# A change to a kernel

A Trainium2 kernel in Tile for eight cores. Each change is traced through the code before it is run; then its result is given, and at the end why.

## The inputs

From the reference program:

~~~python
kernel_name = 'mk_xattn_ffn_d1_seqx_r4_1f0990'
~~~

The reference program's inputs, by name, type and shape, before any split over the cores:

~~~text
x: bfloat16 [16, 256, 512]
ctx_2048: bfloat16 [16, 256, 512]
L0_xattn_Wq: bfloat16 [512, 512]
L0_xattn_bq: bfloat16 [512]
L0_xattn_Wk: bfloat16 [512, 512]
L0_xattn_bk: bfloat16 [512]
L0_xattn_Wv: bfloat16 [512, 512]
L0_xattn_bv: bfloat16 [512]
L0_xattn_Wo: bfloat16 [512, 512]
L0_xattn_bo: bfloat16 [512]
L0_ffn_gate_weight: bfloat16 [8, 512]
L0_ffn_gate_up_weights: bfloat16 [8, 704, 512]
L0_ffn_down_weights: bfloat16 [8, 512, 352]
L0_ffn_shared_gate_up: bfloat16 [1408, 512]
L0_ffn_shared_down: bfloat16 [512, 704]
~~~

## The kernel

This version passes the check below.

~~~python
import concourse.bass as bass
import concourse.tile as tile
from concourse import mybir
from concourse.masks import make_identity
BF = mybir.dt.bfloat16
F32 = mybir.dt.float32
U32 = mybir.dt.uint32
ALU = mybir.AluOpType
ACTF = mybir.ActivationFunctionType
AX = mybir.AxisListType
R8 = ("core_a", "core_b", "hbm")
GROUPS = [list(range(8))]
NEG = -1.0e30
CAP = 128
NS = 8 * CAP
def input_shard_spec():
    return {
        "x": (R8, None, None),
        "ctx_2048": (R8, None, None),
        "L0_ffn_gate_up_weights": (R8, None, None),
        "L0_ffn_down_weights": (R8, None, None),
        "L0_ffn_shared_gate_up": (R8, None),
        "L0_ffn_shared_down": (R8, None),
    }
def kernel(tc, ins, outs):
    nc = tc.nc
    out = outs[0]
    D = 512
    x_d = ins["x"][:, :, :].rearrange("a s d -> (a s) d").rearrange("(t p) d -> p t d", p=128)
    c_d = ins["ctx_2048"][:, :, :].rearrange("a s d -> (a s) d").rearrange("(t p) d -> p t d", p=128)
    xs = [nc.dram_tensor("xs_scratch%d" % b, [NS, D], BF) for b in range(2)]
    ys = [nc.dram_tensor("ys_scratch%d" % b, [NS, D], BF) for b in range(2)]
    from contextlib import ExitStack
    with ExitStack() as es:
        const = es.enter_context(tc.sbuf_pool(name="const", bufs=1))
        wts = es.enter_context(tc.sbuf_pool(name="wts", bufs=1))
        sml = es.enter_context(tc.sbuf_pool(name="sml", bufs=2))
        psp = es.enter_context(tc.psum_pool(name="ps", bufs=2))
        work_cm = tc.sbuf_pool(name="work", bufs=2)
        work = work_cm.__enter__()
        early_cm = tc.sbuf_pool(name="early", bufs=1)
        early = early_cm.__enter__()
        big_cm = tc.psum_pool(name="psbig", bufs=1)
        bigp = big_cm.__enter__()
        ident = const.tile([128, 128], BF, name="ident")
        make_identity(nc, ident[:])
        ctx_sb = wts.tile([128, 4, D], BF, name="ctx_sb", tag="cx")
        x_sb = wts.tile([128, 4, D], BF, name="x_sb", tag="xx")
        wn = {n: early.tile([128, 4, D], BF, name="wn_" + n, tag="wn", bufs=3) for n in "kqvo"}
        dn_w = early.tile([128, 4, D], BF, name="dn_n", tag="wn", bufs=3)
        dn_n = dn_w[:].rearrange("p a b -> p (a b)")[:, 0:4 * 352].rearrange("p (c f) -> p c f", c=4)
        wsrc = {n: ins["L0_xattn_W" + n][:, :].rearrange("(c p) d -> p c d", p=128) for n in "kvqo"}
        gu_n = wts.tile([128, 6, D], BF, name="gu_n", tag="gs")
        sgu_n = early.tile([128, 2, D], BF, name="sgu_n")
        sd_n = early.tile([64, 704], BF, name="sd_n")
        gw_n = early.tile([8, D], BF, name="gw_n")
        brow = early.tile([128, 3, D], BF, name="brow")
        bo_bc = early.tile([128, D], BF, name="bo_bc")
        nc.vector.memset(brow[:], 0.0)
        sgu_src = ins["L0_ffn_shared_gate_up"]
        gu_src = ins["L0_ffn_gate_up_weights"]
        nc.sync.dma_start(out=ctx_sb[:, 0:2], in_=c_d[:, 0:2])
        nc.scalar.dma_start(out=wn["k"][:], in_=wsrc["k"])
        nc.sync.dma_start(out=x_sb[:, 0:2], in_=x_d[:, 0:2])
        nc.scalar.dma_start(out=wn["q"][:], in_=wsrc["q"])
        for i, n in enumerate("kvq"):
            nc.sync.dma_start(out=brow[0:1, i, :], in_=ins["L0_xattn_b" + n][:].rearrange("(o d) -> o d", o=1))
        nc.sync.dma_start(out=wn["v"][:], in_=wsrc["v"])
        nc.sync.dma_start(out=ctx_sb[:, 2:4], in_=c_d[:, 2:4])
        nc.sync.dma_start(out=x_sb[:, 2:4], in_=x_d[:, 2:4])
        nc.sync.dma_start(out=sgu_n[:, 0, :], in_=sgu_src[0:128, :])
        nc.sync.dma_start(out=sgu_n[0:48, 1, :], in_=sgu_src[128:176, :])
        nc.sync.dma_start(out=gu_n[:, 0:5, :], in_=gu_src[0, 0:640, :].rearrange("(c p) d -> p c d", p=128))
        nc.sync.dma_start(out=gu_n[0:64, 5, :], in_=gu_src[0, 640:704, :])
        nc.sync.dma_start(out=bo_bc[:], in_=ins["L0_xattn_bo"][:].rearrange("(o d) -> o d", o=1).to_broadcast([128, D]))
        nc.sync.dma_start(out=sd_n[:], in_=ins["L0_ffn_shared_down"][:, :])
        nc.sync.dma_start(out=gw_n[:], in_=ins["L0_ffn_gate_weight"][:, :])
        nc.sync.dma_start(out=wn["o"][:], in_=wsrc["o"])
        nc.sync.dma_start(out=dn_n, in_=ins["L0_ffn_down_weights"][0, :, :].rearrange("(c p) f -> p c f", p=128))
        ones = const.tile([128, 128], BF, name="ones")
        nc.vector.memset(ones[:], 1.0)
        mhalf = const.tile([128, 2], F32, name="mhalf")
        nc.vector.memset(mhalf[:], -0.5)
        sel = const.tile([128, 4, 2, 16], BF, name="sel")
        nc.vector.memset(sel[:], 0.0)
        nc.gpsimd.affine_select(out=sel[:], in_=sel[:], pattern=[[0, 4], [-1, 2], [0, 16]],
                                compare_op=ALU.not_equal, fill=1.0, base=0, channel_multiplier=1)
        mneg = const.tile([128, 8, 2, 16], BF, name="mneg")
        nc.vector.memset(mneg[:], NEG)
        nc.gpsimd.affine_select(out=mneg[:], in_=mneg[:], pattern=[[0, 8], [-1, 2], [0, 16]],
                                compare_op=ALU.not_equal, fill=0.0, base=0, channel_multiplier=1)
        zrow = early.tile([128, D], BF, name="zrow")
        nc.vector.memset(zrow[:], 0.0)
        econst = const.tile([128, 2, 8], F32, name="econst")
        nc.vector.memset(econst[:], 2.718281828459045)
        upper = const.tile([128, 128], BF, name="upper")
        iota8 = const.tile([128, 8], F32, name="iota8")
        ebase = const.tile([128, 8], F32, name="ebase")
        def late_consts():
            nc.gpsimd.affine_select(out=upper[:], in_=ones[:], pattern=[[1, 128]],
                                    compare_op=ALU.is_gt, fill=0.0, base=0, channel_multiplier=-1)
            nc.gpsimd.iota(iota8[:], pattern=[[1, 8]], base=0, channel_multiplier=0, allow_small_or_imprecise_dtypes=True)
            nc.gpsimd.iota(ebase[:], pattern=[[CAP, 8]], base=0, channel_multiplier=0, allow_small_or_imprecise_dtypes=True)
        flip = [0]
        def evac(o, i):
            flip[0] ^= 1
            if flip[0]:
                nc.vector.tensor_copy(o, i)
            else:
                nc.scalar.copy(o, i)
        def ln_stats(src, nm):
            st = sml.tile([128, 2, 6], F32, name="st" + nm)
            mv = sml.tile([128, 2, 2], F32, name="mv" + nm)
            rs = sml.tile([128, 2], F32, name="rs" + nm)
            for t in range(2):
                nc.vector.bn_stats(st[:, t], src[:, t])
            for t in range(2):
                nc.vector.bn_aggr(mv[:, t], st[:, t])
            nc.vector.tensor_scalar(out=rs[:], in0=mv[:, :, 1], scalar1=1e-5, scalar2=None, op0=ALU.add)
            nc.gpsimd.tensor_tensor(out=rs[:], in0=rs[:], in1=mhalf[:], op=ALU.pow)
            return mv, rs
        def ln_norm(dst, src, mr):
            mv, rs = mr
            for t in range(2):
                nc.vector.tensor_scalar(out=dst[:, t], in0=src[:, t], scalar1=mv[:, t, 0:1], scalar2=rs[:, t:t + 1],
                                        op0=ALU.subtract, op1=ALU.mult)
        def tok_T(src, dst, b):
            tp = psp.tile([128, 4, 2, 128], BF, name="tp", tag="tp")
            for t in range(2):
                for c in range(4):
                    nc.tensor.transpose(tp[:, c, t, :], src[:, t, c * 128:(c + 1) * 128], ident[:])
            return tp
        def w_T(src, dst, act=False):
            for c2 in range(2):
                tp = psp.tile([128, 2, 4, 128], BF, name="tp", tag="tp")
                for c in range(2):
                    for r in range(4):
                        nc.tensor.transpose(tp[:, c, r, :], src[:, r, (c2 * 2 + c) * 128:(c2 * 2 + c + 1) * 128], ident[:])
                (nc.vector.tensor_copy if c2 and not act else nc.scalar.copy)(dst[:, c2 * 2:c2 * 2 + 2, :], tp[:].rearrange("p c r k -> p c (r k)"))
        ctxT = early.tile([128, 4, D], BF, name="ctxT")
        ctxV = {}
        wT = {n: early.tile([128, 4, D], BF, name="wT_" + n, tag="wT", bufs=3) for n in "kqvo"}
        xnT = early.tile([128, 4, D], BF, name="xnT")
        KT = early.tile([128, 4, D], BF, name="KT")
        QT = early.tile([128, 4, D], BF, name="QT")
        V2 = early.tile([128, 4, D], BF, name="V2")
        x1 = wts.tile([128, 4, D], F32, name="x1")
        xn = early.tile([128, 4, D], BF, name="xn")
        def project(n, lhs, bias_idx):
            p = psp.tile([128, D], F32, name="mm", tag="mm")
            for c in range(4):
                nc.tensor.matmul(p[:], lhsT=lhs(c), rhs=wT[n][:, c, :], start=(c == 0), stop=(c == 3 and bias_idx is None))
            if bias_idx is not None:
                nc.tensor.matmul(p[:], lhsT=ones[:], rhs=brow[:, bias_idx, :], start=False, stop=True)
            return p
        def do_K(t):
            p = project("k", lambda c: ctxT[:, c, t * 128:(t + 1) * 128], 0)
            s = work.tile([128, D], BF, name="k_sb", tag="pj", bufs=3)
            nc.scalar.copy(s[:], p[:])
            nc.vector.transpose(KT[:, t, :].rearrange("p (q h) -> p h q", h=16), s[:])
        def do_Q(t):
            p = project("q", lambda c: xnT[:, c, t * 128:(t + 1) * 128], 2)
            s = work.tile([128, D], BF, name="q_sb", tag="pj", bufs=3)
            nc.scalar.copy(s[:], p[:])
            nc.vector.transpose(QT[:, t, :].rearrange("p (q h) -> p h q", h=16), s[:])
        def do_V(t):
            return do_V2(t, do_V1(t))
        def do_V1(t):
            p = project("v", lambda c: ctxV[t // 2][:, c, (t % 2) * 128:(t % 2 + 1) * 128], 1)
            s = work.tile([128, D], BF, name="v_sb", tag="vsb", bufs=2)
            nc.scalar.copy(s[:], p[:])
            return s
        def do_V2(t, s):
            vt = work.tile([128, D], BF, name="vt", tag="pj", bufs=3)
            nc.vector.transpose(vt[:], s[:])
            nc.vector.transpose(V2[:, t, :], vt[:].rearrange("p (g b s) -> p b s g", g=16, s=2))
        def ctx_T(b):
            tp = tok_T(ctx_sb[:, 2 * b:2 * b + 2], None, b)
            nc.vector.tensor_copy(ctxT[:, :, b * 256:(b + 1) * 256], tp[:].rearrange("p c t k -> p c (t k)"))
            ctxV[b] = early.tile([128, 4, 256], BF, name="ctxV", tag="ctxV", bufs=2)
            for t in range(2):
                nc.scalar.copy(ctxV[b][:, :, t * 128:(t + 1) * 128].rearrange("p c (g j e) -> p c g j e", j=4, g=4),
                               tp[:, :, t, :].rearrange("p c (j g e) -> p c g j e", j=4, g=4))
        def xn_T(b):
            tp = tok_T(xn[:, 2 * b:2 * b + 2], None, b)
            nc.scalar.copy(xnT[:, :, b * 256:(b + 1) * 256], tp[:].rearrange("p c t k -> p c (t k)"))
        S = bigp.tile([128, 4, 2, 256], F32, name="big", tag="big", bufs=1)
        def scores(b):
            for j in range(4):
                nc.tensor.matmul(S[:, j, b, :], lhsT=sel[:].rearrange("p c s h -> p (c s h)"),
                                 rhs=mneg[:].rearrange("p b s g -> p (b s g)"), start=True, stop=False, skip_group_check=True)
            for tt in range(2):
                t = b * 2 + tt
                for i in range(4):
                    for c in range(4):
                        for j in range(4):
                            o = (8 * c + 2 * i) * 16
                            nc.tensor.matmul(S[32 * c:32 * c + 32, j, b, tt * 128 + i * 32: tt * 128 + i * 32 + 32],
                                             lhsT=QT[32 * j:32 * j + 32, t, o:o + 32], rhs=KT[32 * j:32 * j + 32, t, o:o + 32],
                                             start=False, stop=True, skip_group_check=True,
                                             tile_position=(32 * j, 32 * c))
        def softmax_a(b):
            Sv = S[:, :, b, :].rearrange("p j (b k) -> p j b k", k=32)
            mx = sml.tile([128, 4, 8], F32, name="mx")
            nc.vector.tensor_reduce(out=mx[:], in_=Sv, axis=AX.X, op=ALU.max)
            nc.vector.tensor_tensor(out=Sv, in0=Sv, in1=mx[:].unsqueeze(3).to_broadcast([128, 4, 8, 32]), op=ALU.subtract)
            ex = work.tile([128, 4, 8, 32], BF, name="ex", bufs=2)
            nc.scalar.activation(ex[:], Sv, ACTF.Exp)
            return ex
        def softmax_b(ex):
            sm = sml.tile([128, 4, 8], F32, name="sm")
            nc.vector.tensor_reduce(out=sm[:], in_=ex[:], axis=AX.X, op=ALU.add)
            nc.vector.reciprocal(sm[:], sm[:])
            nc.vector.tensor_tensor(out=ex[:], in0=ex[:], in1=sm[:].unsqueeze(3).to_broadcast([128, 4, 8, 32]), op=ALU.mult)
        def softmax_c(ex):
            wt_ = work.tile([128, 4, 8, 32], BF, name="wgtT", bufs=1)
            nc.vector.transpose(wt_[:].rearrange("p j b k -> p (j b k)"), ex[:].rearrange("p j b k -> p (j b k)"))
            return wt_
        def av(b, wt_):
            for tt in range(2):
                t = b * 2 + tt
                v2 = V2[:, t, :].rearrange("p (b d) -> p b d", d=32)
                for i in range(4):
                    for j in range(4):
                        for c in range(4):
                            ov = S[32 * j:32 * j + 32, c, b, tt * 128:(tt + 1) * 128].rearrange("p (h e) -> p e h", h=16)
                            nc.tensor.matmul(ov[:, 2 * i:2 * i + 2, :],
                                             lhsT=v2[32 * c:32 * c + 32, j * 4 + i, :],
                                             rhs=wt_[32 * c:32 * c + 32, j, tt * 4 + i, :],
                                             start=True, stop=True, skip_group_check=True,
                                             tile_position=(32 * c, 32 * j))
            osb = work.tile([128, 2, 16, 4, 8], BF, name="osb", bufs=1)
            at = work.tile([128, 2, D], BF, name="at", bufs=1)
            for tt in range(2):
                nc.scalar.copy(osb[:, tt].rearrange("p h c e -> p c h e"),
                                   S[:, :, b, tt * 128:(tt + 1) * 128].rearrange("p c (h e) -> p c h e", h=16))
                nc.vector.transpose(at[:, tt], osb[:, tt].rearrange("p h c e -> p (h c e)"))
            return at
        def at_T(b, at):
            tp = psp.tile([128, 4, 2, 128], BF, name="tp", tag="tp")
            for t in range(2):
                for c in range(4):
                    nc.tensor.transpose(tp[:, c, t, :], at[:, t, c * 128:(c + 1) * 128], ident[:])
            atT = work.tile([128, 4, 2, 128], BF, name="atT", bufs=1)
            nc.scalar.copy(atT[:], tp[:])
            return atT
        def o_proj(b, atT):
            for t in range(2):
                p = project("o", lambda c: atT[:, c, t, :], None)
                nc.vector.tensor_tensor(out=x1[:, 2 * b + t, :], in0=p[:], in1=x1[:, 2 * b + t, :], op=ALU.add)
            return ln_stats(x1[:, 2 * b:2 * b + 2, :], "b")
        def o_norm(b, mr):
            ln_norm(h2[:, 2 * b:2 * b + 2, :], x1[:, 2 * b:2 * b + 2, :], mr)
        def h2_T(b):
            tp = psp.tile([128, 4, 2, 128], BF, name="tp", tag="tp")
            for t in range(2):
                for c in range(4):
                    nc.tensor.transpose(tp[:, c, t, :], h2[:, 2 * b + t, c * 128:(c + 1) * 128], ident[:])
            nc.scalar.copy(h2T[:, :, b * 256:(b + 1) * 256], tp[:].rearrange("p c t k -> p c (t k)"))
        guT = early.tile([128, 4, 704], BF, name="guT")
        dnT = early.tile([128, 3, D], BF, name="dnT")
        sguT = early.tile([128, 4, 176], BF, name="sguT")
        sdT = early.tile([128, 6, 64], BF, name="sdT")
        nc.vector.memset(dnT[0:32, 2, :], 0.0)
        nc.vector.memset(sdT[0:64, 5, :], 0.0)
        gwT = wts.tile([128, 4, 8], BF, name="gwT")
        a_gu = wts.tile([128, 8, 4 * 704], BF, name="a_gu")
        a_dn = wts.tile([128, 8, 3 * D], BF, name="a_dn")
        a_sgu = wts.tile([128, 4, 1408], BF, name="a_sgu")
        a_sd = wts.tile([128, 8, 6 * 64], BF, name="a_sd")
        def sgu_T():
            tp = psp.tile([128, 4, 176], BF, name="tp", tag="tp")
            for c in range(4):
                nc.tensor.transpose(tp[:, c, 0:128], sgu_n[:, 0, c * 128:(c + 1) * 128], ident[:])
                nc.tensor.transpose(tp[:, c, 128:176], sgu_n[0:48, 1, c * 128:(c + 1) * 128], ident[0:48, 0:48])
            evac(sguT[:], tp[:])
        def gu_T():
            for c in range(4):
                tp = psp.tile([128, 704], BF, name="tp", tag="tp")
                for r in range(6):
                    pr = 128 if r < 5 else 64
                    nc.tensor.transpose(tp[:, r * 128:r * 128 + pr], gu_n[0:pr, r, c * 128:(c + 1) * 128], ident[0:pr, 0:pr])
                nc.scalar.copy(guT[:, c, :], tp[:])
        def dn_T():
            tp = psp.tile([128, 6, 64], BF, name="tp", tag="tp")
            for f in range(6):
                f0 = f * 128 if f < 5 else 576
                nc.tensor.transpose(tp[:, f, :], sd_n[:, f0:f0 + 128], ident[0:64, 0:64])
            nc.scalar.copy(sdT[:, 0:5, :], tp[:, 0:5, :])
            nc.scalar.copy(sdT[64:128, 5, :], tp[64:128, 5, :])
            for f, f0 in enumerate((0, 128, 224)):
                tp = psp.tile([128, 4, 128], BF, name="tp", tag="tp")
                for c in range(4):
                    nc.tensor.transpose(tp[:, c, :], dn_n[:, c, f0:f0 + 128], ident[:])
                tpv = tp[:].rearrange("p c k -> p (c k)")
                if f < 2:
                    nc.scalar.copy(dnT[:, f, :], tpv)
                else:
                    nc.scalar.copy(dnT[32:64, f, :], tpv[32:64])
                    nc.scalar.copy(dnT[64:128, f, :], tpv[64:128])
            tp = psp.tile([128, 4, 8], BF, name="tp", tag="tp")
            for c in range(4):
                nc.tensor.transpose(tp[:, c, :], gw_n[:, c * 128:(c + 1) * 128], ident[0:8, 0:8])
            nc.scalar.copy(gwT[:], tp[:])
        Mall = wts.tile([128, 4, 8], BF, name="Mall")
        idx_s = wts.tile([128, 8], U32, name="idx_s")
        idx_g = wts.tile([128, 8], U32, name="idx_g")
        wgt2 = wts.tile([128, 4, 2], F32, name="wgt2")
        lgs = wts.tile([128, 4, 8], F32, name="lgs")
        m8s = wts.tile([128, 4, 8], F32, name="m8s")
        okm = wts.tile([128, 4, 2], F32, name="okm")
        ohall = wts.tile([128, 4, 2, 8], F32, name="ohall")
        nmax = wts.tile([1, 2], F32, name="nmax")
        nmaxu = wts.tile([1, 1], U32, name="nmaxu")
        cntu = wts.tile([1, 2, 8], U32, name="cntu")
        last_dve = {}
        scat = [[], []]
        SYNC = mybir.DependencyInfo(mybir.DependencyClass.Sync, mybir.DependencyReason.DATA)
        def gating(b):
            ts_ = (2 * b, 2 * b + 1)
            lp = psp.tile([128, 2, 8], F32, name="mm", tag="mm")
            for k, t in enumerate(ts_):
                for c in range(4):
                    nc.tensor.matmul(lp[:, k, :], lhsT=h2T[:, c, t * 128:(t + 1) * 128], rhs=gwT[:, c, :], start=(c == 0), stop=(c == 3))
            lg = lgs[:, 2 * b:2 * b + 2, :]
            nc.vector.tensor_copy(lg, lp[:])
            ix = sml.tile([128, 2, 8], U32, name="ix")
            for k, t in enumerate(ts_):
                nc.vector.max(m8s[:, t, :], lgs[:, t, :])
            for k, t in enumerate(ts_):
                nc.vector.max_index(ix[:, k, :], m8s[:, t, :], lgs[:, t, :])
            ixf = sml.tile([128, 2, 2], F32, name="ixf")
            nc.vector.tensor_copy(ixf[:], ix[:, :, 0:2])
            oh = ohall[:, 2 * b:2 * b + 2]
            nc.vector.tensor_tensor(out=oh, in0=iota8[:].unsqueeze(1).unsqueeze(1).to_broadcast([128, 2, 2, 8]),
                                    in1=ixf[:].unsqueeze(3).to_broadcast([128, 2, 2, 8]), op=ALU.is_equal)
            nc.vector.tensor_tensor(out=Mall[:, 2 * b:2 * b + 2, :], in0=oh[:, :, 0, :], in1=oh[:, :, 1, :], op=ALU.add)
            return ixf
        def gating2(b, ixf):
            ts_ = (2 * b, 2 * b + 1)
            oh = ohall[:, 2 * b:2 * b + 2]
            rp = psp.tile([128, 3, 8], F32, name="mm", tag="mm")
            nc.tensor.matmul(rp[:, 0, :], lhsT=upper[:], rhs=Mall[:, 2 * b, :], start=True, stop=True)
            nc.tensor.matmul(rp[:, 1, :], lhsT=ones[:], rhs=Mall[:, 2 * b, :], start=True, stop=False)
            nc.tensor.matmul(rp[:, 1, :], lhsT=upper[:], rhs=Mall[:, 2 * b + 1, :], start=False, stop=True)
            nc.tensor.matmul(rp[:, 2, :], lhsT=ones[:], rhs=Mall[:, 2 * b, :], start=True, stop=False)
            nc.tensor.matmul(rp[:, 2, :], lhsT=ones[:], rhs=Mall[:, 2 * b + 1, :], start=False, stop=True)
            rk = sml.tile([128, 2, 8], F32, name="rk")
            nc.vector.tensor_tensor(out=rk[:], in0=rp[:, 0:2], in1=ebase[:].unsqueeze(1).to_broadcast([128, 2, 8]), op=ALU.add)
            cnt = sml.tile([1, 8], F32, name="cnt")
            nc.scalar.copy(cnt[:], rp[0:1, 2, :])
            pr = sml.tile([128, 2, 2, 8], F32, name="pr")
            nc.vector.tensor_tensor(out=pr[:], in0=oh, in1=rk[:].unsqueeze(2).to_broadcast([128, 2, 2, 8]), op=ALU.mult)
            sl = sml.tile([128, 2, 2], F32, name="sl")
            nc.vector.tensor_reduce(out=sl[:], in_=pr[:], axis=AX.X, op=ALU.add)
            r_ = sml.tile([128, 2, 2], F32, name="r_")
            nc.vector.scalar_tensor_tensor(out=r_[:], in0=ixf[:], scalar=-float(CAP), in1=sl[:], op0=ALU.mult, op1=ALU.add)
            ok = okm[:, 2 * b:2 * b + 2, :]
            nc.vector.tensor_scalar(out=ok, in0=r_[:], scalar1=float(CAP), scalar2=None, op0=ALU.is_lt)
            nc.vector.tensor_tensor(out=idx_g[:, 4 * b:4 * b + 4].rearrange("p (k a) -> p k a", a=2), in0=sl[:], in1=ok, op=ALU.mult)
            ov = sml.tile([128, 2, 2], F32, name="ov")
            nc.vector.tensor_scalar(out=ov[:], in0=r_[:], scalar1=float(CAP), scalar2=100000.0, op0=ALU.is_ge, op1=ALU.mult)
            nc.vector.tensor_tensor(out=idx_s[:, 4 * b:4 * b + 4].rearrange("p (k a) -> p k a", a=2), in0=sl[:], in1=ov[:], op=ALU.add)
            for k, t in enumerate(ts_):
                for a in range(2):
                    col = 2 * t + a
                    sc = nc.gpsimd.indirect_dma_start(out=xs[b][:, :], out_offset=bass.IndirectOffsetOnAxis(ap=idx_s[:, col:col + 1], axis=0),
                                                      in_=h2[:, t, :], in_offset=None, bounds_check=NS - 1, oob_is_err=False)
                    tc.add_manual_dep(sc.ins, zf[b].ins.name, SYNC, reason="zero rows first")
                    for p_ in scat[b]:
                        tc.declare_no_dep(sc.ins, p_.ins, reason="slots are distinct rows")
                    scat[b].append(sc)
            nc.vector.tensor_scalar(out=cntu[:, b, :], in0=cnt[:], scalar1=16.0, scalar2=float(CAP), op0=ALU.max, op1=ALU.min)
            nc.vector.tensor_reduce(out=nmax[:, b:b + 1], in_=cnt[:], axis=AX.X, op=ALU.max)
            if b == 1:
                nc.vector.tensor_tensor(out=nmaxu[:], in0=nmax[:, 0:1], in1=nmax[:, 1:2], op=ALU.max)
        def gate_w(b):
            ts2 = slice(2 * b, 2 * b + 2)
            wr = choice_weights(b)
            nc.vector.tensor_tensor(out=wgt2[:, ts2], in0=wr[:], in1=okm[:, ts2], op=ALU.mult)
        def choice_weights(b):
            ts2 = slice(2 * b, 2 * b + 2)
            ee = sml.tile([128, 2, 8], F32, name="ee")
            es_ = sml.tile([128, 2], F32, name="es")
            wr = sml.tile([128, 2, 2], F32, name="wr")
            nc.vector.tensor_tensor(out=ee[:], in0=m8s[:, ts2], in1=m8s[:, ts2, 0:1].to_broadcast([128, 2, 8]), op=ALU.subtract)
            nc.gpsimd.tensor_tensor(out=ee[:], in0=econst[:], in1=ee[:], op=ALU.pow)
            nc.vector.tensor_reduce(out=es_[:], in_=ee[:], axis=AX.X, op=ALU.add)
            nc.vector.reciprocal(es_[:], es_[:])
            nc.vector.tensor_tensor(out=wr[:], in0=ee[:, :, 0:2], in1=es_[:].unsqueeze(2).to_broadcast([128, 2, 2]), op=ALU.mult)
            return wr
        def overflow(b):
            ts2 = slice(2 * b, 2 * b + 2)
            wr = choice_weights(b)
            no = sml.tile([128, 2, 2], F32, name="no")
            nc.vector.tensor_scalar(out=no[:], in0=okm[:, ts2], scalar1=-1.0, scalar2=1.0, op0=ALU.mult, op1=ALU.add)
            nc.vector.tensor_tensor(out=no[:], in0=no[:], in1=wr[:], op=ALU.mult)
            w8 = sml.tile([128, 2, 2, 8], F32, name="w8")
            nc.vector.tensor_tensor(out=w8[:], in0=ohall[:, ts2], in1=no[:].unsqueeze(3).to_broadcast([128, 2, 2, 8]), op=ALU.mult)
            cw = sml.tile([128, 2, 8], F32, name="cw")
            nc.vector.tensor_tensor(out=cw[:], in0=w8[:, :, 0], in1=w8[:, :, 1], op=ALU.add)
            for e in range(8):
                ad = sml.tile([128, 3, 256], BF, name="ad")
                for i, f0 in enumerate((0, 128, 224)):
                    p = psp.tile([128, 2, 256], F32, name="mm", tag="mm")
                    for k in range(2):
                        for c in range(4):
                            nc.tensor.matmul(p[:, k, :], lhsT=a_gu[:, e, c * 704 + 352 * k + f0:c * 704 + 352 * k + f0 + 128],
                                             rhs=h2T[:, c, b * 256:(b + 1) * 256], start=(c == 0), stop=(c == 3))
                    sg = sml.tile([128, 256], BF, name="sg", tag="sg", bufs=3)
                    nc.scalar.activation(sg[:], p[:, 0, :], ACTF.Silu)
                    nc.vector.tensor_tensor(out=ad[:, i, :], in0=p[:, 1, :], in1=sg[:], op=ALU.mult)
                for k in range(2):
                    pd = psp.tile([128, D], F32, name="mm", tag="mm")
                    for i in range(3):
                        nc.tensor.matmul(pd[:], lhsT=ad[:, i, k * 128:(k + 1) * 128], rhs=a_dn[:, e, i * D:(i + 1) * D],
                                         start=(i == 0), stop=(i == 2))
                    t = 2 * b + k
                    nc.vector.scalar_tensor_tensor(out=x1[:, t, :], in0=pd[:], scalar=cw[:, k, e:e + 1], in1=x1[:, t, :],
                                                   op0=ALU.mult, op1=ALU.add)
        sch = (0, 128, 256, 384, 512, 576)
        def shared_gu(b, i0=0, i1=6):
            for i, f0 in enumerate(sch):
                if not i0 <= i < i1:
                    continue
                p = psp.tile([128, 2, 256], F32, name="mm", tag="mm")
                for k in range(2):
                    for c in range(4):
                        nc.tensor.matmul(p[:, k, :], lhsT=a_sgu[:, c, 704 * k + f0:704 * k + f0 + 128],
                                         rhs=h2T[:, c, b * 256:(b + 1) * 256], start=(c == 0), stop=(c == 3))
                sg = sml.tile([128, 256], BF, name="sg", tag="sg", bufs=3)
                nc.scalar.activation(sg[:], p[:, 0, :], ACTF.Silu)
                nc.vector.tensor_tensor(out=sact[:, i, b * 256:(b + 1) * 256], in0=p[:, 1, :], in1=sg[:], op=ALU.mult)
        EV = mybir.EngineType
        with tc.manual_schedule(engines={EV.DVE, EV.Activation, EV.PE, EV.Pool, EV.SP}), \
                tc.collective(replica_groups=GROUPS, shared_outs=[a_sgu[:], a_gu[:], a_sd[:], a_dn[:]], sems=4) as cc:
            ctx_T(0)
            w_T(wn["k"], wT["k"])
            mr = ln_stats(x_sb[:, 0:2], "a")
            do_K(0)
            ln_norm(xn[:, 0:2], x_sb[:, 0:2], mr)
            do_K(1)
            w_T(wn["q"], wT["q"])
            xn_T(0)
            late_consts()
            do_Q(0)
            do_Q(1)
            w_T(wn["v"], wT["v"])
            mr = ln_stats(x_sb[:, 2:4], "a")
            scores(0)
            sv0 = do_V1(0)
            ex0 = softmax_a(0)
            sv1 = do_V1(1)
            ln_norm(xn[:, 2:4], x_sb[:, 2:4], mr)
            do_V2(0, sv0)
            ctx_T(1)
            xn_T(1)
            softmax_b(ex0)
            wt0 = softmax_c(ex0)
            sgu_T()
            i0 = cc.remote_dma_broadcast_einops(a_sgu[:], sguT[:], remote_sem=cc.sems[0], repeat="R p c f -> S p c (R f)")
            do_V2(1, sv1)
            do_K(2)
            do_K(3)
            gu_T()
            i1 = cc.remote_dma_broadcast_einops(a_gu[:], guT[:].rearrange("p c f -> p (c f)"), remote_sem=cc.sems[1], repeat="R p f -> S p R f")
            do_Q(2)
            do_Q(3)
            at0 = av(0, wt0)
            w_T(wn["o"], wT["o"], act=True)
            sv2 = do_V1(2)
            scores(1)
            atT0 = at_T(0, at0)
            for t in range(4):
                nc.gpsimd.tensor_tensor(out=x1[:, t, :], in0=x_sb[:, t, :], in1=bo_bc[:], op=ALU.add)
            ex1 = softmax_a(1)
            mr0 = o_proj(0, atT0)
            sv3 = do_V1(3)
            dn_T()
            i2 = cc.remote_dma_broadcast_einops(a_dn[:], dnT[:].rearrange("p c f -> p (c f)"), remote_sem=cc.sems[2], repeat="R p f -> S p R f")
            i3 = cc.remote_dma_broadcast_einops(a_sd[:], sdT[:].rearrange("p c f -> p (c f)"), remote_sem=cc.sems[3], repeat="R p f -> S p R f")
            cc.wait_inc(cc.sems[0], i0, acquire=[a_sgu[:]])
            cc.wait_inc(cc.sems[1], i1, acquire=[a_gu[:]])
            cc.wait_inc(cc.sems[2], i2, acquire=[a_dn[:]])
            cc.wait_inc(cc.sems[3], i3, acquire=[a_sd[:]])
            h2 = wts.tile([128, 4, D], BF, name="h2", tag="xx")
            h2T = wts.tile([128, 4, D], BF, name="h2T", tag="cx")
            sact = wts.tile([128, 6, D], BF, name="sact", tag="gs")
            zf = []
            for b in range(2):
                zf.append(nc.sync.dma_start(out=xs[b][:, :].rearrange("(n p) d -> p n d", p=128), in_=zrow[:].unsqueeze(1).to_broadcast([128, NS // 128, D])))
            do_V2(2, sv2)
            o_norm(0, mr0)
            h2_T(0)
            softmax_b(ex1)
            do_V2(3, sv3)
            ixf0 = gating(0)
            wt1 = softmax_c(ex1)
            gating2(0, ixf0)
            at1 = av(1, wt1)
            shared_gu(0, 0, 2)
            atT1 = at_T(1, at1)
            shared_gu(0, 2, 3)
            mr1 = o_proj(1, atT1)
            shared_gu(0, 3, 5)
            o_norm(1, mr1)
            shared_gu(0, 5, 6)
            h2_T(1)
            ixf1 = gating(1)
            shared_gu(1, 0, 1)
            gating2(1, ixf1)
            shared_gu(1, 1, 6)
        n_big = nc.values_load(nmaxu[0:1, 0:1], min_val=0, max_val=256,
                               skip_runtime_bounds_check_because="a batch has 256 tokens, so no count is larger")
        with tc.If(n_big > CAP):
            overflow(0)
            overflow(1)
        big_cm.__exit__(None, None, None)
        early_cm.__exit__(None, None, None)
        work_cm.__exit__(None, None, None)
        late = es.enter_context(tc.tile_pool(name="late", bufs=1, reuse_waits="tile"))
        psf = es.enter_context(tc.tile_pool(name="psffn", bufs=2, space=bass.MemoryType.PSUM, reuse_waits="tile"))
        actR = late.tile([128, 3, NS], BF, name="actR")
        gup = [psf.tile([128, 2, 2, 128], F32, name="gu%d" % k, tag="gu%d" % k, bufs=1) for k in range(2)]
        for k in range(2):
            nc.vector.memset(gup[k][:], 0.0)
        def load_xg(b):
            xg = late.tile([128, 8, D], BF, name="xg", tag="xg", bufs=1)
            for g in range(2):
                ld = nc.sync.dma_start(out=xg[:, 4 * g:4 * g + 4, :], in_=xs[b][g * 512:(g + 1) * 512, :].rearrange("(n p) d -> p n d", p=128))
                for p_ in scat[b]:
                    tc.add_manual_dep(ld.ins, p_.ins.name, SYNC, reason="all rows are in place")
            return xg
        def xg_T(xg, xgT, pair):
            tp = psp.tile([128, 4, 2, 128], BF, name="tp", tag="tp")
            for k in range(2):
                for c in range(4):
                    nc.tensor.transpose(tp[:, c, k, :], xg[:, 2 * pair + k, c * 128:(c + 1) * 128], ident[:])
            evac(xgT[:, :, pair * 256:(pair + 1) * 256], tp[:].rearrange("p c t k -> p c (t k)"))
        def slot_shapes(b):
            _, n = nc.values_load_multi_w_load_instructions(cntu[0:1, b, :], engines=[EV.PE], min_val=16, max_val=CAP,
                                                            skip_runtime_bounds_check_because="counts are clamped to 16..CAP")
            sr = [nc.tensor.shape_register(8 * b + e) for e in range(8)]
            for e in range(8):
                nc.tensor.move_shape([sr[e]], [[(1, n[e])]])
            return sr
        def routed_gu(pair, xgT, sr):
            for i, f0 in enumerate((0, 128, 224)):
                p = gup[(pair * 3 + i) % 2]
                for k in range(2):
                    for q in range(2):
                        e = 2 * pair + q
                        for c in range(4):
                            nc.tensor.matmul(p[:, k, q, :].shape_from_register(sr[e]),
                                             lhsT=a_gu[:, e, c * 704 + 352 * k + f0:c * 704 + 352 * k + f0 + 128],
                                             rhs=xgT[:, c, e * CAP:(e + 1) * CAP].shape_from_register(sr[e]), start=(c == 0), stop=(c == 3))
                sg = sml.tile([128, 256], BF, name="sg", tag="sg", bufs=3)
                nc.scalar.activation(sg[:], p[:, 0].rearrange("p q n -> p (q n)"), ACTF.Silu)
                nc.vector.tensor_tensor(out=actR[:, i, pair * 256:(pair + 1) * 256], in0=p[:, 1].rearrange("p q n -> p (q n)"), in1=sg[:], op=ALU.mult)
        def routed_down(b, pair):
            yt = late.tile([128, 2, D], BF, name="yt", tag="yt", bufs=3)
            for q in range(2):
                e = 2 * pair + q
                pd = psf.tile([128, D], F32, name="pd", tag="pd")
                for i in range(3):
                    nc.tensor.matmul(pd[:], lhsT=actR[:, i, e * CAP:(e + 1) * CAP], rhs=a_dn[:, e, i * D:(i + 1) * D],
                                     start=(i == 0), stop=(i == 2))
                evac(yt[:, q, :], pd[:])
            nc.sync.dma_start(out=ys[b][pair * 256:(pair + 1) * 256, :].rearrange("(m p) d -> p m d", p=128), in_=yt[:])
        def routed(b, xg):
            xgT = late.tile([128, 4, NS], BF, name="xgT", tag="xgT", bufs=1)
            sr = slot_shapes(b)
            xg_T(xg, xgT, 0)
            xg_T(xg, xgT, 1)
            for pr_ in range(4):
                routed_gu(pr_, xgT, sr)
                if pr_ < 2:
                    xg_T(xg, xgT, pr_ + 2)
                if pr_:
                    routed_down(b, pr_ - 1)
            routed_down(b, 3)
        def gathers(b):
            gt = [late.tile([128, D], BF, name="gt%d" % k, tag="gt%d" % k, bufs=1) for k in range(4)]
            for k in range(4):
                nc.gpsimd.indirect_dma_start(out=gt[k][:], out_offset=None, in_=ys[b][:, :],
                                             in_offset=bass.IndirectOffsetOnAxis(ap=idx_g[:, 4 * b + k:4 * b + k + 1], axis=0),
                                             bounds_check=NS - 1, oob_is_err=False)
            return gt
        ob = [late.tile([128, D], BF, name="ob%d" % t) for t in range(4)]
        every = [late.tile([128, 8, D], BF, name="every%d" % t, tag="every%d" % t) for t in range(4)]
        o_d = out[:, :, :].rearrange("a s d -> (a s) d").rearrange("(r t p) d -> p r t d", r=8, p=128)
        def shared_down(b, gt):
            for k in range(2):
                t = 2 * b + k
                pd = psf.tile([128, D], F32, name="pd", tag="pd")
                for i in range(6):
                    nc.tensor.matmul(pd[:], lhsT=sact[:, i, t * 128:(t + 1) * 128], rhs=a_sd[:, :, i * 64:(i + 1) * 64], start=(i == 0), stop=(i == 5))
                nc.vector.tensor_tensor(out=x1[:, t, :], in0=pd[:], in1=x1[:, t, :], op=ALU.add)
        def combine(b, gt):
            for k in range(2):
                t = 2 * b + k
                nc.vector.scalar_tensor_tensor(out=x1[:, t, :], in0=gt[2 * k][:], scalar=wgt2[:, t, 0:1], in1=x1[:, t, :], op0=ALU.mult, op1=ALU.add)
                nc.vector.scalar_tensor_tensor(out=ob[t][:], in0=gt[2 * k + 1][:], scalar=wgt2[:, t, 1:2], in1=x1[:, t, :], op0=ALU.mult, op1=ALU.add)
        xg0 = load_xg(0)
        routed(0, xg0)
        shared_down(0, None)
        gt0 = gathers(0)
        xg1 = load_xg(1)
        with tc.collective(replica_groups=GROUPS, shared_outs=[e[:] for e in every], sems=4) as cc:
            def send(t):
                inc = cc.remote_dma_broadcast_einops(every[t][:], ob[t][:], remote_sem=cc.sems[t], repeat="R p f -> S p R f")
                cc.wait_inc(cc.sems[t], inc, acquire=[every[t][:]])
                nc.sync.dma_start(out=o_d[:, :, t, :], in_=every[t][:])
            gate_w(0)
            gate_w(1)
            combine(0, gt0)
            send(0)
            send(1)
            routed(1, xg1)
            shared_down(1, None)
            gt1 = gathers(1)
            combine(1, gt1)
            send(2)
            send(3)
~~~

## The check

Each version is built for the chip and then run in the instruction-level simulator with its race detector on. The run must end, and the outputs must be finite and agree with the reference within bounds. A version can fail by a data race, a semaphore race, a deadlock, NaN or inf, wrong values, a read of memory that it has not written, or a refusal by the build. The simulator fills memory that was never written with NaN and refuses most reads of bytes that still belong to an earlier tile. Tile gives a tile its slot at its first write; tiles of one tag take their slots in the order in which the code first writes them, while other ready work may be reordered; a deadlock over slots is found when the kernel is built.

## Change 1, to the kernel above

~~~diff
--- before.py
+++ after.py
@@ -42,6 +42,8 @@
         early = early_cm.__enter__()
         big_cm = tc.psum_pool(name="psbig", bufs=1)
         bigp = big_cm.__enter__()
+        ones = const.tile([128, 128], BF, name="ones")
+        nc.vector.memset(ones[:], 1.0)
         ident = const.tile([128, 128], BF, name="ident")
         make_identity(nc, ident[:])
         ctx_sb = wts.tile([128, 4, D], BF, name="ctx_sb", tag="cx")
@@ -77,8 +79,6 @@
         nc.sync.dma_start(out=gw_n[:], in_=ins["L0_ffn_gate_weight"][:, :])
         nc.sync.dma_start(out=wn["o"][:], in_=wsrc["o"])
         nc.sync.dma_start(out=dn_n, in_=ins["L0_ffn_down_weights"][0, :, :].rearrange("(c p) f -> p c f", p=128))
-        ones = const.tile([128, 128], BF, name="ones")
-        nc.vector.memset(ones[:], 1.0)
         mhalf = const.tile([128, 2], F32, name="mhalf")
         nc.vector.memset(mhalf[:], -0.5)
         sel = const.tile([128, 4, 2, 16], BF, name="sel")
@@ -273,7 +273,7 @@
             for c in range(4):
                 nc.tensor.transpose(tp[:, c, 0:128], sgu_n[:, 0, c * 128:(c + 1) * 128], ident[:])
                 nc.tensor.transpose(tp[:, c, 128:176], sgu_n[0:48, 1, c * 128:(c + 1) * 128], ident[0:48, 0:48])
-            evac(sguT[:], tp[:])
+            nc.scalar.copy(sguT[:], tp[:])
         def gu_T():
             for c in range(4):
                 tp = psp.tile([128, 704], BF, name="tp", tag="tp")
@@ -374,24 +374,26 @@
             nc.vector.tensor_reduce(out=nmax[:, b:b + 1], in_=cnt[:], axis=AX.X, op=ALU.max)
             if b == 1:
                 nc.vector.tensor_tensor(out=nmaxu[:], in0=nmax[:, 0:1], in1=nmax[:, 1:2], op=ALU.max)
-        def gate_w(b):
+        def gate_w(b, ee):
             ts2 = slice(2 * b, 2 * b + 2)
-            wr = choice_weights(b)
+            wr = choice_weights_b(ee)
             nc.vector.tensor_tensor(out=wgt2[:, ts2], in0=wr[:], in1=okm[:, ts2], op=ALU.mult)
-        def choice_weights(b):
+        def choice_weights_a(b, nm="ee"):
             ts2 = slice(2 * b, 2 * b + 2)
-            ee = sml.tile([128, 2, 8], F32, name="ee")
+            ee = sml.tile([128, 2, 8], F32, name=nm)
+            nc.vector.tensor_tensor(out=ee[:], in0=m8s[:, ts2], in1=m8s[:, ts2, 0:1].to_broadcast([128, 2, 8]), op=ALU.subtract)
+            nc.gpsimd.tensor_tensor(out=ee[:], in0=econst[:], in1=ee[:], op=ALU.pow)
+            return ee
+        def choice_weights_b(ee):
             es_ = sml.tile([128, 2], F32, name="es")
             wr = sml.tile([128, 2, 2], F32, name="wr")
-            nc.vector.tensor_tensor(out=ee[:], in0=m8s[:, ts2], in1=m8s[:, ts2, 0:1].to_broadcast([128, 2, 8]), op=ALU.subtract)
-            nc.gpsimd.tensor_tensor(out=ee[:], in0=econst[:], in1=ee[:], op=ALU.pow)
             nc.vector.tensor_reduce(out=es_[:], in_=ee[:], axis=AX.X, op=ALU.add)
             nc.vector.reciprocal(es_[:], es_[:])
             nc.vector.tensor_tensor(out=wr[:], in0=ee[:, :, 0:2], in1=es_[:].unsqueeze(2).to_broadcast([128, 2, 2]), op=ALU.mult)
             return wr
         def overflow(b):
             ts2 = slice(2 * b, 2 * b + 2)
-            wr = choice_weights(b)
+            wr = choice_weights_b(choice_weights_a(b, "eeo"))
             no = sml.tile([128, 2, 2], F32, name="no")
             nc.vector.tensor_scalar(out=no[:], in0=okm[:, ts2], scalar1=-1.0, scalar2=1.0, op0=ALU.mult, op1=ALU.add)
             nc.vector.tensor_tensor(out=no[:], in0=no[:], in1=wr[:], op=ALU.mult)
@@ -434,81 +436,86 @@
         EV = mybir.EngineType
         with tc.manual_schedule(engines={EV.DVE, EV.Activation, EV.PE, EV.Pool, EV.SP}), \
                 tc.collective(replica_groups=GROUPS, shared_outs=[a_sgu[:], a_gu[:], a_sd[:], a_dn[:]], sems=4) as cc:
+            warm = psp.tile([128, D], F32, name="mm", tag="mm")
+            for k in range(20):
+                nc.tensor.matmul(warm[:, 0:128], lhsT=ones[:], rhs=ones[:], start=True, stop=True)
             ctx_T(0)
+            mr = ln_stats(x_sb[:, 0:2], "a")
             w_T(wn["k"], wT["k"])
-            mr = ln_stats(x_sb[:, 0:2], "a")
+            ln_norm(xn[:, 0:2], x_sb[:, 0:2], mr)
             do_K(0)
-            ln_norm(xn[:, 0:2], x_sb[:, 0:2], mr)
             do_K(1)
+            xn_T(0)
             w_T(wn["q"], wT["q"])
-            xn_T(0)
             late_consts()
+            ctx_T(1)
+            mr = ln_stats(x_sb[:, 2:4], "a")
             do_Q(0)
             do_Q(1)
+            ln_norm(xn[:, 2:4], x_sb[:, 2:4], mr)
             w_T(wn["v"], wT["v"])
-            mr = ln_stats(x_sb[:, 2:4], "a")
             scores(0)
+            xn_T(1)
             sv0 = do_V1(0)
             ex0 = softmax_a(0)
             sv1 = do_V1(1)
-            ln_norm(xn[:, 2:4], x_sb[:, 2:4], mr)
             do_V2(0, sv0)
-            ctx_T(1)
-            xn_T(1)
             softmax_b(ex0)
             wt0 = softmax_c(ex0)
             sgu_T()
             i0 = cc.remote_dma_broadcast_einops(a_sgu[:], sguT[:], remote_sem=cc.sems[0], repeat="R p c f -> S p c (R f)")
+            gu_T()
+            i1 = cc.remote_dma_broadcast_einops(a_gu[:], guT[:].rearrange("p c f -> p (c f)"), remote_sem=cc.sems[1], repeat="R p f -> S p R f")
             do_V2(1, sv1)
             do_K(2)
             do_K(3)
-            gu_T()
-            i1 = cc.remote_dma_broadcast_einops(a_gu[:], guT[:].rearrange("p c f -> p (c f)"), remote_sem=cc.sems[1], repeat="R p f -> S p R f")
+            at0 = av(0, wt0)
+            for t in range(4):
+                nc.gpsimd.tensor_tensor(out=x1[:, t, :], in0=x_sb[:, t, :], in1=bo_bc[:], op=ALU.add)
             do_Q(2)
             do_Q(3)
-            at0 = av(0, wt0)
-            w_T(wn["o"], wT["o"], act=True)
+            atT0 = at_T(0, at0)
+            w_T(wn["o"], wT["o"])
+            mr0 = o_proj(0, atT0)
+            scores(1)
+            h2 = wts.tile([128, 4, D], BF, name="h2", tag="xx")
+            h2T = wts.tile([128, 4, D], BF, name="h2T", tag="cx")
+            sact = wts.tile([128, 6, D], BF, name="sact", tag="gs")
+            zf = []
+            for b in range(2):
+                zf.append(nc.sync.dma_start(out=xs[b][:, :].rearrange("(n p) d -> p n d", p=128), in_=zrow[:].unsqueeze(1).to_broadcast([128, NS // 128, D])))
             sv2 = do_V1(2)
-            scores(1)
-            atT0 = at_T(0, at0)
-            for t in range(4):
-                nc.gpsimd.tensor_tensor(out=x1[:, t, :], in0=x_sb[:, t, :], in1=bo_bc[:], op=ALU.add)
+            dn_T()
+            o_norm(0, mr0)
+            h2_T(0)
             ex1 = softmax_a(1)
-            mr0 = o_proj(0, atT0)
             sv3 = do_V1(3)
-            dn_T()
+            ixf0 = gating(0)
+            do_V2(2, sv2)
+            gating2(0, ixf0)
             i2 = cc.remote_dma_broadcast_einops(a_dn[:], dnT[:].rearrange("p c f -> p (c f)"), remote_sem=cc.sems[2], repeat="R p f -> S p R f")
             i3 = cc.remote_dma_broadcast_einops(a_sd[:], sdT[:].rearrange("p c f -> p (c f)"), remote_sem=cc.sems[3], repeat="R p f -> S p R f")
             cc.wait_inc(cc.sems[0], i0, acquire=[a_sgu[:]])
             cc.wait_inc(cc.sems[1], i1, acquire=[a_gu[:]])
             cc.wait_inc(cc.sems[2], i2, acquire=[a_dn[:]])
             cc.wait_inc(cc.sems[3], i3, acquire=[a_sd[:]])
-            h2 = wts.tile([128, 4, D], BF, name="h2", tag="xx")
-            h2T = wts.tile([128, 4, D], BF, name="h2T", tag="cx")
-            sact = wts.tile([128, 6, D], BF, name="sact", tag="gs")
-            zf = []
-            for b in range(2):
-                zf.append(nc.sync.dma_start(out=xs[b][:, :].rearrange("(n p) d -> p n d", p=128), in_=zrow[:].unsqueeze(1).to_broadcast([128, NS // 128, D])))
-            do_V2(2, sv2)
-            o_norm(0, mr0)
-            h2_T(0)
+            do_V2(3, sv3)
             softmax_b(ex1)
-            do_V2(3, sv3)
-            ixf0 = gating(0)
             wt1 = softmax_c(ex1)
-            gating2(0, ixf0)
+            shared_gu(0, 0, 2)
             at1 = av(1, wt1)
-            shared_gu(0, 0, 2)
+            shared_gu(0, 2, 4)
             atT1 = at_T(1, at1)
-            shared_gu(0, 2, 3)
+            shared_gu(0, 4, 5)
             mr1 = o_proj(1, atT1)
-            shared_gu(0, 3, 5)
+            shared_gu(0, 5, 6)
             o_norm(1, mr1)
-            shared_gu(0, 5, 6)
             h2_T(1)
             ixf1 = gating(1)
             shared_gu(1, 0, 1)
             gating2(1, ixf1)
+            ee0 = choice_weights_a(0)
+            ee1 = choice_weights_a(1)
             shared_gu(1, 1, 6)
         n_big = nc.values_load(nmaxu[0:1, 0:1], min_val=0, max_val=256,
                                skip_runtime_bounds_check_because="a batch has 256 tokens, so no count is larger")
@@ -611,8 +618,8 @@
                 inc = cc.remote_dma_broadcast_einops(every[t][:], ob[t][:], remote_sem=cc.sems[t], repeat="R p f -> S p R f")
                 cc.wait_inc(cc.sems[t], inc, acquire=[every[t][:]])
                 nc.sync.dma_start(out=o_d[:, :, t, :], in_=every[t][:])
-            gate_w(0)
-            gate_w(1)
+            gate_w(0, ee0)
+            gate_w(1, ee1)
             combine(0, gt0)
             send(0)
             send(1)
~~~

### Trace

1. The hunks, in order.
 - `ones` and its `nc.vector.memset` move above `ident` (pool `const`).
 - `sgu_T` evacuates with `nc.scalar.copy` instead of `evac`, which touches `sguT` and the `flip` parity.
 - `choice_weights` splits into `choice_weights_a` (tile `ee`, or `eeo`) and `choice_weights_b`. `gate_w` takes `ee`.
 - In the main schedule, 20 warm matmuls go into a new `mm` tile. `ctx_T(1)`, `xn_T(1)` and `ln_norm` move up, as do `i1`, `av(0)`, the `x1` adds, `o_proj(0)`, and `h2`, `h2T`, `sact`, `zf`. `dn_T`, `h2_T(0)`, `gating(0)` and `gating2(0)` come before `i2`, `i3` and the waits. `w_T(wn["o"], ...)` drops `act=True`. `choice_weights_a(0)` and `(1)` end the block.
 - The late calls become `gate_w(0, ee0)` and `gate_w(1, ee1)`.

2. Warm matmuls. Output `warm[:, 0:128]` is 128 fp32 columns, 512 bytes of one bank, from bf16 `ones` of [128,128]. The writer of `ones` is its memset, now in the code ahead of the loop. Trips 0, 10 and 19 are all `start=True, stop=True` into the same columns. Could overlapping writes race? The Trainium skill's PSUM page states that matmuls start and complete in program order, so these land in order. `warm` has no reader, so its slot waits only on PE's own writes. Tag `mm` has two slots: `warm`, then `do_K(0)`, then `do_K(1)` in the first slot, whose `start=(c == 0)` clears the bits left set. PSUM stays at 2 `tp` + 2 `mm` + 4 `big` = 8 banks.

3. `mr` is one Python name assigned twice. The order is `ln_stats(x_sb[:, 0:2])`, `ln_norm(xn[:, 0:2])`, `xn_T(0)`, then `ln_stats(x_sb[:, 2:4])`, `ln_norm(xn[:, 2:4])`, `xn_T(1)`. Each norm uses its own statistics.

4. First reads against writes. `scores(0)` needs QT and KT 0 and 1: `do_K(0)`, `do_K(1)`, `do_Q(0)` and `do_Q(1)` precede it. `av(0)` needs V2 0 and 1 and `wt0`: `do_V2(0)`, `do_V2(1, sv1)` and `softmax_c(ex0)` precede it. `scores(1)` follows `do_K(2)`, `do_K(3)`, `do_Q(2)` and `do_Q(3)`. `av(1)` follows `do_V2(2)`, `do_V2(3)` and `wt1`. `o_proj(0)` reads `x1`, written by the Pool adds placed after `av(0)`. `gating(0)` reads `gwT`, whose writer ends `dn_T`, and `dn_T` stands before `o_norm(0)`. `upper`, `iota8` and `ebase` come from `late_consts`, far earlier.

5. Slots. Does any tile wait for a reader that comes later in the code?
 - `wT` (3): k, q, v, o. The fourth takes k's slot, and `do_K(3)` precedes `w_T(wn["o"])`.
 - `wn`: "o" takes k's slot and `dn_w` takes q's. Both transposes come early.
 - `vsb` (2): `sv2` needs `do_V2(0)`, `sv3` needs `do_V2(1)`, both earlier.
 - `pj` (3): every tile is consumed by the next DVE transposes in its own call.
 - `wgtT`, `at`, `osb`, `atT` (1 each): `wt1` follows `av(0)`; `at1` follows `at_T(0)`; `atT1` follows `o_proj(0)`.
 - `xx`: `h2` is first written in `o_norm(0)`. The last reads of `x_sb` are the four Pool adds, earlier. `cx`: `h2T` comes after `ctx_T(1)`. `gs`: `sact` comes after `gu_T`.
 All point backwards in program order, so no cycle forms.

6. The four banks of `S`. Bank j holds both halves: 2 × 256 × 4 = 2048 bytes. A `start=True` in `scores(1)` clears bits for both halves of bank j. Could that damage batch 0? `av(0)` is complete in PE order by then, and its matmuls need no later accumulation; the clear removes bits, not data. The reverse also needs a test: an `av(0)` start inside `scores(1)` would break accumulation, but PE order is fixed by `manual_schedule`, and the two blocks do not interleave. The ACT copies to `osb` read those banks; same-tensor bank tracking orders them before PE's writes.

7. `ee0` and `ee1` live until the late collective. `sml` has two bufs. Would `overflow` need a third? It calls `choice_weights_a(b, "eeo")`. If the tag followed the variable `ee` rather than `name=`, the third write would wait on `gate_w`, which comes later. The passing lines point to this: `ob%d` tiles have only names, in a `bufs=1` pool, and `combine(0)` writes `ob[0]` and `ob[1]` before `send(0)` reads `ob[0]`. One shared slot there would make the write of `ob[1]` wait for that read, which is a hint and no proof; the name is likely the tag. `eeo` is separate, used twice, and each use is read inside `overflow`. `m8s` is complete after `gating(1)`; `econst` is [128,2,8], matching. The Pool `pow` operands are all SBUF, so the PSUM ban does not apply.

8. Space, since a tag is added. Per partition: `wts` 110464, `early` 73728, `work` 17408, `const` 1696, `sml` 7168, in all 210464 with 32-byte rounding. `eeo` adds 2 × 64 = 128, giving 210592. The SBUF page of the Trainium skill leaves about 208 KiB, so about 2,200 bytes remain.

9. Collective order. Each send has its own semaphore and its own wait, so the increments cannot mix. `i2` and `i3` now follow `gating2(0)`; `dnT` and `sdT` are filled by `dn_T` before that. `shared_gu(0, 0, 2)`, the first reader of `a_sgu`, stays after `cc.wait_inc(cc.sems[0], ...)`. Its pieces 0–2, 2–4, 4–5 and 5–6 cover all six chunks of `sact`. The scatter of batch 0 needs `zf[0]`, appended earlier, with the same manual dependency. All cores run the same order.

10. `sgu_T` on ACT reads PSUM and writes SBUF, legal for that engine. The shifted `flip` only swaps DVE and ACT for later copies, both legal. `w_T` without `act` sends its second half to DVE, the form used for k, q and v.

11. No step leads to a failure. The riskiest new access is the read of `ee0` and `ee1` after the conditional; the separate `eeo` name closes it. The residual risk is in the queue used by the remote sends, whose lines are not printed. A pass is forecast.

Verdict before the run: it passes the check (chance of passing: 86 in 100).

### Result

The version passed the check.

## Why change 1 passed

A near version deadlocked:

~~~text
concourse.bass_interp.DeadlockException: Deadlock detected!
Tile ee_1502 (needed by I-1501, BassTileConditionalBlock from kernel.py::522) is waiting for a slot of tag 'ee' (without tag= or offset=, a tile's tag is its name) of pool 'sml' (bufs=2); all of that tag's slots are held by ee_1427, ee_1430.
Tile xgT_2726 (needed by I-2777, InstTensorCopy from kernel.py::108) is waiting for a slot of tag 'xgT' (without tag= or offset=, a tile's tag is its name) of pool 'late' (bufs=1); all of that tag's slots are held by xgT_2309.
[cut]
~~~

From that version to this one:

~~~diff
--- before.py
+++ after.py
@@ -379,7 +379,7 @@
             wr = choice_weights_b(ee)
             nc.vector.tensor_tensor(out=wgt2[:, ts2], in0=wr[:], in1=okm[:, ts2], op=ALU.mult)
-        def choice_weights_a(b):
+        def choice_weights_a(b, nm="ee"):
             ts2 = slice(2 * b, 2 * b + 2)
-            ee = sml.tile([128, 2, 8], F32, name="ee")
+            ee = sml.tile([128, 2, 8], F32, name=nm)
             nc.vector.tensor_tensor(out=ee[:], in0=m8s[:, ts2], in1=m8s[:, ts2, 0:1].to_broadcast([128, 2, 8]), op=ALU.subtract)
             nc.gpsimd.tensor_tensor(out=ee[:], in0=econst[:], in1=ee[:], op=ALU.pow)
@@ -394,5 +394,5 @@
         def overflow(b):
             ts2 = slice(2 * b, 2 * b + 2)
-            wr = choice_weights_b(choice_weights_a(b))
+            wr = choice_weights_b(choice_weights_a(b, "eeo"))
             no = sml.tile([128, 2, 2], F32, name="no")
             nc.vector.tensor_scalar(out=no[:], in0=okm[:, ts2], scalar1=-1.0, scalar2=1.0, op0=ALU.mult, op1=ALU.add)
~~~

The change moves the first half of the gate weights ahead of the branch. `ee0 = choice_weights_a(0)` and `ee1 = choice_weights_a(1)` are written inside the main schedule, and their last readers, `gate_w(0, ee0)` and `gate_w(1, ee1)`, stand after `with tc.If(n_big > CAP)`. Between them `overflow(0)` and `overflow(1)` each write another tile from the same helper. Pool `sml` has `bufs=2`.

In the near version the helper always used `name="ee"`. Its message says `ee_1502`, needed by a `BassTileConditionalBlock`, waits for a slot of tag `ee` while `ee_1427` and `ee_1430` hold both. Those are `ee0` and `ee1`: the code writes just two such tiles before the block. Their release needs `gate_w`, whose `es` and `wr` tiles are of tags that `overflow` writes first inside the block and so take their slots after it, so the wait closes a cycle. The `xgT` line is likely a consequence.

The rule is in the message: without `tag=` or `offset=`, a tile's tag is its name. The line that keeps this version right is `choice_weights_b(choice_weights_a(b, "eeo"))`, with `name=nm`. Tag `eeo` has its own two slots; `overflow` writes it twice and reads each tile within its own call. Tag `ee` then sees two tiles only.

The near version's fault is found at build, so it gives no program. The passing run settles nothing about the chip.

The trace in hindsight. Step 7 decided it: it asked whether `overflow` would need a third tile of the tag, found that such a write would wait on `gate_w`, and closed it with the separate name. That is the near version's deadlock. Two statements elsewhere are false, without effect on the verdict. Step 1 says that `choice_weights_a(0)` and `(1)` end the block, but `shared_gu(1, 1, 6)` follows them. Step 5 says that all the slot waits point backwards in program order, but the DMAs into `wn["o"]` and `dn_n` stand ahead of `w_T(wn["k"], ...)` and `w_T(wn["q"], ...)`, whose reads free their slots; no cycle forms because those transposes need neither DMA.

Recounted: step 8's pool sums give 210464, with `eeo` 210592, leaving about 2,200 under about 212,800; step 2's PSUM count is 8 banks. Step 7 inferred that the name is the tag from the `ob%d` tiles; the message now states it directly. Step 11 left a doubt on unprinted lines, the queue of the remote sends; the pass settles it for the simulator only.

To carry over. When a helper is split so that its tiles stay live across a conditional block, count the tiles of that tag with reads still to come after the block, and check whether the block writes the same tag while they hold any of its slots.
